# A change to a kernel

A Trainium2 kernel in raw Bass. Each change is traced through the code before it is run; then its result is given, and at the end why.

## The inputs

From the reference program:

~~~python
kernel_name = 'mk_xattn_seq_d2_seqx_r4_8bc5f0'
~~~

The reference program's inputs, by name, type and shape:

~~~text
x: float32 [16, 112, 256]
ctx_768: float32 [16, 375, 192]
L0_xattn_ln1_g: float32 [4, 256]
L0_xattn_ln1_b: float32 [4, 256]
L0_xattn_w_qkv: float32 [4, 256, 3072]
L0_xattn_w_sa_o: float32 [4, 1024, 256]
L0_xattn_b_sa_o: float32 [4, 256]
L0_xattn_ln2_g: float32 [4, 256]
L0_xattn_ln2_b: float32 [4, 256]
L0_xattn_w_q: float32 [4, 256, 1024]
L0_xattn_w_kv: float32 [4, 192, 2048]
L0_xattn_w_ca_o: float32 [4, 1024, 256]
L0_xattn_b_ca_o: float32 [4, 256]
L0_xattn_ln3_g: float32 [4, 256]
L0_xattn_ln3_b: float32 [4, 256]
L0_xattn_w_ff1: float32 [4, 256, 1024]
L0_xattn_b_ff1: float32 [4, 1024]
L0_xattn_w_ff2: float32 [4, 1024, 256]
L0_xattn_b_ff2: float32 [4, 256]
L1_xattn_W_proj: float32 [192, 256]
L1_xattn_b_proj: float32 [256]
L1_xattn_g_state: float32 [256]
L1_xattn_beta_state: float32 [256]
L1_xattn_g_input: float32 [256]
L1_xattn_beta_input: float32 [256]
L1_xattn_g_out: float32 [256]
L1_xattn_beta_out: float32 [256]
L1_xattn_W_u: float32 [512, 256]
L1_xattn_b_u: float32 [256]
L1_xattn_W_r: float32 [512, 256]
L1_xattn_b_r: float32 [256]
L1_xattn_W_n: float32 [512, 256]
L1_xattn_b_n: float32 [256]
~~~

## The kernel

This version passes the check below. Parts that the changes do not touch are left out, as marked.

~~~python
import concourse.bass as bass
from concourse import mybir
from contextlib import ExitStack
INPUTS = ['x', 'ctx_768',
          'L0_xattn_ln1_g', 'L0_xattn_ln1_b', 'L0_xattn_w_qkv', 'L0_xattn_w_sa_o', 'L0_xattn_b_sa_o',
          'L0_xattn_ln2_g', 'L0_xattn_ln2_b', 'L0_xattn_w_q', 'L0_xattn_w_kv', 'L0_xattn_w_ca_o', 'L0_xattn_b_ca_o',
          'L0_xattn_ln3_g', 'L0_xattn_ln3_b', 'L0_xattn_w_ff1', 'L0_xattn_b_ff1', 'L0_xattn_w_ff2', 'L0_xattn_b_ff2',
          'L1_xattn_W_proj', 'L1_xattn_b_proj', 'L1_xattn_g_state', 'L1_xattn_beta_state',
          'L1_xattn_g_input', 'L1_xattn_beta_input', 'L1_xattn_g_out', 'L1_xattn_beta_out',
          'L1_xattn_W_u', 'L1_xattn_b_u', 'L1_xattn_W_r', 'L1_xattn_b_r', 'L1_xattn_W_n', 'L1_xattn_b_n']
def xattn_stack_kernel(nc, x, ctx_768, ln1_g, ln1_b, w_qkv, w_sa_o, b_sa_o, ln2_g, ln2_b, w_q, w_kv, w_ca_o, b_ca_o,
                       ln3_g, ln3_b, w_ff1, b_ff1, w_ff2, b_ff2, W_proj, b_proj, g_state, beta_state,
                       g_input, beta_input, g_out, beta_out, W_u, b_u, W_r, b_r, W_n, b_n, out):
    f32 = mybir.dt.float32
    f32r = mybir.dt.float32r
    ALU = mybir.AluOpType
    ACT = mybir.ActivationFunctionType
    AX = mybir.AxisListType
    ds = bass.ds
    B, T, D = x.shape
    S, C = ctx_768.shape[1:]
    L = w_qkv.shape[0]
    INNER = w_q.shape[2]
    DH = 64
    H = INNER // DH
    HP = H // 2
    SP = S + S % 2
    KT = 3
    KC = S // KT
    CL = C - 128
    PAIRS = B // 2
    T2 = 2 * T
    BLK = 1024
    SLOTS = 4
    ROUNDS = B // 4
    SCALE = DH ** -0.5
    SCALE_OUT = float(D) ** -0.5
    EPS = 1e-5
    PHASES = 3
    SA_J, CA_J, FF_J, L1_J = 18, 38, 4, 12
    ctx = ExitStack()
    with ctx:
        def sb(name, shape, dt=f32):
            return ctx.enter_context(nc.sbuf_tensor(name, shape, dt))
        def sem(name):
            return ctx.enter_context(nc.semaphore(name))
        X = sb("X", [T, B, D])
        WH = sb("WH", [128, 8 * BLK], f32r)
        WL = sb("WL", [128, 8 * BLK], f32r)
# ... lines 50 to 60 left out
        qT = sb("qT", [128, HP, T2])
        kz = sb("kz", [128, HP, 2, T2])
        V = sb("V", [128, 2, KT * INNER])
        qhh = sb("qhh", [128, 2, 2, T], f32r)
        qzl = sb("qzl", [128, 2, 2, T], f32r)
        KS = sb("KS", [128, 2, 2, SP], f32r)
        CT = sb("CT", [128, 2, 3, SP], f32r)
        P = sb("P", [T, 2, 4 * T])
        PT = sb("PT", [128, 2, 4 * T])
# ... lines 70 to 74 left out
        nb = sb("nb", [T, 2, 4])
        O = sb("O", [128, 2, 8 * DH])
# ... lines 77 to 81 left out
        OB = sb("OB", [T, L * PHASES, D])
        hcols = sb("hcols", [128, 4])
        LNV = 2 * L + 2
        FF_V = 6 * LNV
# ... lines 86 to 105 left out
        GO = O[0:T, 0, :].rearrange("p (v d) -> p v d", v=2)
        BP = O[0:KC, 1, 0:D]
# ... lines 108 to 111 left out
        def bank(name):
            return ctx.enter_context(nc.psum_tensor(name, [128, 512], f32))
        PJ = [bank(f"proj{i}") for i in range(2)]
        SC = [bank(f"scores{i}") for i in range(2)]
        TR = [bank(f"probsT{i}") for i in range(2)]
        OA = [bank(f"attn{i}") for i in range(2)]
        ctx_banks = [(SC[0], TR[0]), (SC[1], TR[1]), (OA[0], PJ[0]), (OA[1], PJ[1])]
        ctxT = nc.dram_tensor("ctxT_scratch", (B, 128, 3 * SP), f32).ap()
# ... lines 120 to 138 left out
        def group(prefix, names, pairs=()):
            return {**{n: sem(f"{prefix}_{n}") for n in names},
                    **{n: [sem(f"{prefix}_{n}{i}") for i in range(2)] for n in pairs}}
        sa = group("sa", ["qk_ready", "v_ready", "s_ready", "nb_ready", "exp_done", "t_ready", "o_ready",
                          "ot_ready", "ot_high", "y_ready", "dve_step"], ["pj_done", "pt_done", "o_done", "y_done"])
        ca = group("ca", ["q_ready", "v_ready", "k_high", "s_ready", "nb_ready", "exp_done", "t_ready", "o_ready",
                          "ot_ready", "ot_high", "y_ready", "dve_step", "qz_done"],
                   ["pj_done", "pt_done", "o_done", "y_done", "k_ready"])
# ... lines 147 to 152 left out
        PRIME = 1
# ... lines 154 to 158 left out
            def __init__(self, eng, s, base, per):
                self.eng, self.s, self.base, self.per, self.n = eng, s, base, per, 0
            def __call__(self, ins, before_aggr=False):
                self.n += 1
                ins.then_inc(self.s, 1)
                self.eng.wait_ge(self.s, self.base + self.n)
                if before_aggr:
                    nc.vector.tensor_copy(spare[:, :], mhalf[0:T, 0:1])
            def close(self):
                assert self.n == self.per, (self.n, self.per)
        def rows_of(w, k, c0, n):
            return lambda lay, h: w[ds(lay, 1), k * 128 + 64 * h:k * 128 + 64 * h + 64, c0:c0 + n].rearrange(
                "l p n -> (l p) n")
        def tiles_of(w, k0, n=4):
            return lambda lay, h: w[ds(lay, 1), k0 * 128:(k0 + n) * 128, :].rearrange(
                "l (k p) n -> p (l k) n", p=128)[64 * h:64 * h + 64]
        def last_rows_of(w, c0, n):
            return lambda lay, h: w[ds(lay, 1), 128:128 + CL, c0:c0 + n].rearrange("l p n -> (l p) n")
        SA_BLOCKS = [(2, rows_of(w_qkv, 0, INNER, BLK)), (4, rows_of(w_qkv, 0, 2 * INNER, BLK)),
# ... lines 178 to 180 left out
        CA_BLOCKS = [(0, rows_of(w_q, 0, 0, BLK)), (1, rows_of(w_q, 1, 0, BLK)),
# ... lines 182 to 184 left out
        FF_BLOCKS = [(0, rows_of(w_ff1, 0, 0, BLK)), (1, rows_of(w_ff1, 1, 0, BLK)),
# ... lines 186 to 190 left out
        PER_LAYER = len(SA_BLOCKS) + len(CA_BLOCKS) + len(FF_BLOCKS)
        SHARED = {"sa": (2, 3, 4, 5), "ca": (14, 15), "ff": (16, 17, 18, 19)}
        LAYER_BLOCKS = SA_BLOCKS + CA_BLOCKS + FF_BLOCKS
# ... lines 194 to 208 left out
        def loads(n, lay):
            return 32 * (lay * (PER_LAYER // SLOTS) + n // SLOTS + 1)
        def split_until(n, lay):
            return PRIME + lay * (PER_LAYER // SLOTS) + n // SLOTS + 1
        def highs(n, lay):
            return 2 * (lay * PER_LAYER + n + 1)
        def wcol(blk, off, n):
            return slice(blk * BLK + off, blk * BLK + off + n)
# ... lines 217 to 219 left out
            def load_block(n, cols_n, src, done_before):
                sp.wait_ge(w_split[n % SLOTS], done_before)
                for h in (1, 0):
                    dst = stage[64 * h:64 * h + 64, n % SLOTS, 0:cols_n]
                    a = src(h)
                    if len(a.shape) == 3:
                        dst = dst.rearrange("p (k n) -> p k n", k=a.shape[1])
                    sp.dma_start(dst, a).then_inc(stage_in[n % SLOTS], 16)
# ... lines 228 to 245 left out
            def load_ctx(pair, b):
                sp.dma_start(CT[:, b, :, :].rearrange("p a s -> p (a s)").bitcast(f32),
                             ctxT[ds(2 * pair + b, 1), :, :].rearrange("o p n -> p (o n)")).then_inc(ctx_in[b], 16)
# ... lines 249 to 276 left out
        def _(pool):
# ... lines 278 to 289 left out
            def split_block(n, blk, cols_n, loaded, high, before):
                pool.wait_ge(stage_in[n % SLOTS], loaded)
                pool.wait_ge(w_split[(n - 1) % SLOTS], before)
                half = min(cols_n, BLK // 2)
                for c in range(0, cols_n, half):
                    nc.gpsimd.tensor_tensor(WH[:, wcol(blk, c, half)], stage[:, n % SLOTS, c:c + half],
                                            zeros[:, 0:half], ALU.add).then_inc(w_high, 1)
                pool.wait_ge(w_high, high)
                nc.gpsimd.tensor_tensor(WL[:, wcol(blk, 0, cols_n)], stage[:, n % SLOTS, 0:cols_n],
                                        WH[:, wcol(blk, 0, cols_n)].bitcast(f32), ALU.subtract) \
                    .then_inc(w_split[n % SLOTS], 1)
            def layer_blocks(blocks, lay, powers):
                pool.wait_ge(ln_rstd, powers)
                for n in blocks:
                    for s, v in last_use(n, lay):
                        pool.wait_ge(s, PRIME + v)
                    split_block(n, LAYER_BLOCKS[n][0], BLK, loads(n, lay), highs(n, lay),
                                split_until(n - 1, lay))
            def power(event, src, dst, ready, done, per=1):
                pool.wait_ge(ready, event)
                nc.gpsimd.tensor_tensor(dst, src, mhalf[0:T, 0:2], ALU.pow).then_inc(done, 1)
            power(1, vare[:, :], rstd[:, :], ln_var, ln_rstd)
            with pool.Fori(0, L) as lay:
# ... lines 313 to 318 left out
                with pool.Fori(0, PAIRS) as pair:
                    pool.wait_ge(w_split[13 % SLOTS], split_until(13, lay))
                    it = lay * PAIRS + pair
                    pool.wait_ge(ca["qz_done"], PRIME + it * (12 * HP))
                    pool.wait_ge(ln_rstd, lay * (PHASES * PAIRS) + PAIRS + pair + 1)
                    power(lay * (PHASES * PAIRS) + PAIRS + pair + 2, vare[:, :], rstd[:, :], ln_var, ln_rstd)
                    pool.wait_ge(ln_rstd, lay * (PHASES * PAIRS) + PAIRS + pair + 2)
                    for hp in range(2 * HP):
# ... lines 327 to 330 left out
                        if hp >= 2:
                            pool.wait_ge(ca["s_ready"], it * (2 * H) + 2 * hp - 2)
                        pool.wait_ge(ca["qz_done"], PRIME + it * (12 * HP) + 6 * hp)
                        for to in (0, 1):
                            for a in range(2):
                                r0 = 64 * (a ^ to)
                                nc.gpsimd.tensor_tensor(qhh[r0:r0 + 64, hp % 2, a, :],
                                                        qT[64 * a:64 * a + 64, h2, b * T:(b + 1) * T],
                                                        zeros[64 * a:64 * a + 64, 0:T], ALU.add).then_inc(ca["qz_done"], 1)
                        pool.wait_ge(ca["qz_done"], PRIME + it * (12 * HP) + 6 * hp + 4)
                        for a in range(2):
                            src = qT[64 * a:64 * a + 64, h2, b * T:(b + 1) * T]
                            nc.gpsimd.tensor_tensor(qzl[64 * a:64 * a + 64, hp % 2, a, :], src,
                                                    qhh[64 * a:64 * a + 64, hp % 2, a, :].bitcast(f32),
                                                    ALU.subtract).then_inc(ca["qz_done"], 1)
                with pool.Fori(0, PAIRS) as pair:
                    pool.wait_ge(ca["qz_done"], PRIME + (lay + 1) * (PAIRS * 12 * HP))
                    pool.wait_ge(ln_rstd, lay * (PHASES * PAIRS) + 2 * PAIRS + pair + 1)
                    power(lay * (PHASES * PAIRS) + 2 * PAIRS + pair + 2, vare[:, :], rstd[:, :], ln_var, ln_rstd)
# ... lines 350 to 367 left out
        def _(pe):
            def three(o, sh, sl, mh, ml, start, stop):
                nc.tensor.matmul(o, sh, mh, start=start, stop=False)
                nc.tensor.matmul(o, sh, ml, start=False, stop=False)
                return nc.tensor.matmul(o, sl, mh, start=False, stop=stop)
            def turn(o, src, n):
                return nc.tensor.transpose(o, src, ident[0:n, 0:n])
            def ln_turn(banks, event, pj=None, j=0):
                for b in range(2):
                    if pj:
                        pj(j + b)
                    pe.wait_ge(ln_xn, event * 2 + b + 1)
                    turn(banks[b][:, 0:T], xn[:, b, 0:128], T)
                    turn(banks[b][:, T:T2], xn[:, b, 128:256], T).then_inc(ln_turned, 1)
            def wait_block(n, lay):
                pe.wait_ge(w_split[n % SLOTS], split_until(n, lay))
# ... lines 384 to 400 left out
            with pe.Fori(0, L) as lay:
                git0 = lay * (PHASES * PAIRS)
                with pe.Fori(0, PAIRS) as pair:
# ... lines 404 to 412 left out
                    def pj(j):
                        pe.wait_ge(sa["pj_done"][j % 2], PRIME + pb + j // 2)
                        return PJ[j % 2]
                    def pj_out(j):
                        pe.wait_ge(sa["pj_done"][j % 2], PRIME + pb + j // 2 + 1)
# ... lines 418 to 426 left out
                    def scores(s):
                        b = s // 4
                        for c in range(2):
                            hp = 2 * (s % 4) + c
                            last = nc.tensor.matmul(SC[s % 2][0:T, c * T2:(c + 1) * T2], qT[:, hp, b * T:(b + 1) * T],
                                                    kz[:, hp, :, b * T:(b + 1) * T], start=True, stop=True)
                        last.then_inc(sa["s_ready"], 1)
# ... lines 434 to 447 left out
                    def turn_out(i, j):
                        o = pj(j)
                        pe.wait_ge(sa["o_done"][i % 2], PRIME + it * 2 + i // 2 + 1)
                        for c in range(4):
                            last = turn(o[:, c * T:(c + 1) * T], O[0:T, i % 2, c * 128:(c + 1) * 128], T)
                        last.then_inc(sa["ot_ready"], 1)
                    def project(b, cs):
                        for c in cs:
                            w = wcol(6, c * D, D)
                            last = three(SC[b][0:T, 0:D], OTh[:, 8 * b + c, :], OTl[:, 8 * b + c, :], WH[:, w], WL[:, w],
                                         c == 0, c == HP - 1)
                        return last
# ... lines 460 to 497 left out
                    turn_out(3, 17)
                    project(0, range(4, HP)).then_inc(sa["y_ready"], 1)
                    pj_out(16)
                    project(1, range(0, 4))
                    pj_out(17)
                    project(1, range(4, HP)).then_inc(sa["y_ready"], 1)
                with pe.Fori(0, PAIRS) as pair:
                    for i in range(2):
# ... lines 506 to 513 left out
                    def pj(j):
                        pe.wait_ge(ca["pj_done"][j % 2], PRIME + pb + j // 2)
                        return PJ[j % 2]
                    def pj_out(j):
                        pe.wait_ge(ca["pj_done"][j % 2], PRIME + pb + j // 2 + 1)
# ... lines 519 to 527 left out
                    def values(b, n):
                        t, c = n // 2, n % 2
                        tt = slice(t * KC, (t + 1) * KC)
                        o = pj(CA_JOBS[("v", b, n)])
                        w, wl = wcol(3, c * 512, 512), wcol(5, c * 512, 512)
                        three(o[0:KC, :], CT[:, b, 0, tt], CT[:, b, 1, tt], WH[:, w], WL[:, w], True, False)
                        nc.tensor.matmul(o[0:KC, :], CT[:, b, 2, tt], WH[:, wl], start=False, stop=False)
                        nc.tensor.matmul(o[0:KC, :], CT[:, b, 2, tt], WL[:, wl], start=False, stop=True) \
                            .then_inc(ca["v_ready"], 1)
                    def keys(hp):
                        b, h2 = hp // HP, hp % HP
                        o = pj(CA_JOBS[("k", hp)])
                        w, wl = wcol(2, h2 * 128, 128), wcol(4, h2 * 128, 128)
                        three(o[:, 0:SP], WH[:, w], WL[:, w], CT[:, b, 0, :], CT[:, b, 1, :], True, False)
                        nc.tensor.matmul(o[:, 0:SP], WH[:, wl], CT[:, b, 2, :], start=False, stop=False)
                        nc.tensor.matmul(o[:, 0:SP], WL[:, wl], CT[:, b, 2, :], start=False, stop=True) \
                            .then_inc(ca["k_ready"][b], 1)
                    def turn_out(i):
                        o = pj(CA_JOBS[("ot", i)])
                        pe.wait_ge(ca["o_done"][i % 2], PRIME + it * 2 + i // 2 + 1)
                        for c in range(4):
                            last = turn(o[:, c * T:(c + 1) * T], O[0:T, i % 2, c * 128:(c + 1) * 128], T)
                        last.then_inc(ca["ot_ready"], 1)
# ... lines 551 to 563 left out
                    def scores(h):
                        hp, a = h // 2, h % 2
                        if h < 2:
                            pe.wait_ge(ca["exp_done"], PRIME + it * (2 * H))
                            pe.wait_ge(ca["y_done"][h], PRIME + it)
                        if a == 0:
                            pe.wait_ge(ca["qz_done"], PRIME + it * (12 * HP) + 6 * hp + 6)
                            pj_out(CA_JOBS[("k", hp)])
                        nc.tensor.matmul(SC[h % 2][0:T, 0:SP], qhh[:, hp % 2, a, :], KS[:, hp % 2, a, :], start=True, stop=False)
                        nc.tensor.matmul(SC[h % 2][0:T, 0:SP], qzl[:, hp % 2, a, :], KS[:, hp % 2, a, :], start=False, stop=True) \
                            .then_inc(ca["s_ready"], 1)
                    def turn_probs(h):
                        pe.wait_ge(ca["exp_done"], PRIME + it * (2 * H) + h + 1)
                        pe.wait_ge(ca["pt_done"][h % 2], PRIME + it * H + h // 2)
                        for t in range(KT):
                            last = turn(TR[h % 2][0:KC, t * T:(t + 1) * T], P[:, h % 2, t * KC:(t + 1) * KC], T)
                        last.then_inc(ca["t_ready"], 1)
# ... lines 581 to 628 left out
                    def pj(j):
                        pe.wait_ge(ff["pj_done"][j % 2], PRIME + pb + j // 2)
                        return PJ[j % 2]
# ... lines 632 to 659 left out
            with pe.Fori(0, PAIRS) as pair:
                pb = pair * (L1_J // 2)
                def pj(j):
                    pe.wait_ge(l1["pj_done"][j % 2], PRIME + pb + j // 2)
                    return PJ[j % 2]
                def pj_out(j):
                    pe.wait_ge(l1["pj_done"][j % 2], PRIME + pb + j // 2 + 1)
# ... lines 667 to 682 left out
                def tokens(b):
                    for n, ts in enumerate(((0, 1), (2,))):
                        o = pj(5 + 2 * b + n)
                        for c, t in enumerate(ts):
                            tt = slice(t * KC, (t + 1) * KC)
                            oc = o[0:KC, c * D:(c + 1) * D]
                            w, wl = wcol(7, 0, D), wcol(0, 0, D)
                            three(oc, CT[:, b, 0, tt], CT[:, b, 1, tt], WH[:, w], WL[:, w], True, False)
                            nc.tensor.matmul(oc, CT[:, b, 2, tt], WH[:, wl], start=False, stop=False)
                            last = nc.tensor.matmul(oc, CT[:, b, 2, tt], WL[:, wl], start=False, stop=True)
                        last.then_inc(l1["tok_ready"], 1)
# ... lines 694 to 718 left out
                o_u = pj(10)
                def gate_half(o, blk, m, h, l, rows):
                    for k in range(2):
                        w = wcol(blk, (rows + k) * D + m * 128, 128)
                        last = three(o[:, m * T2:(m + 1) * T2], WH[:, w], WL[:, w], h[:, k, :], l[:, k, :],
                                     rows == 0 and k == 0, rows == 2 and k == 1)
                    return last
# ... lines 726 to 755 left out
        def _(act):
            def copy(o, i):
                return nc.scalar.activation(o, i, ACT.Copy)
            def affine_done(pj_done, base, j):
                for n in (j, j + 1):
                    act.wait_ge(pj_done[n % 2], PRIME + base + n // 2 + 1)
            def batch(i, u):
                return i * (-4) + (B - 4 + u)
            def load_raw(i, u):
                act.dma_start(craw[u], ctx_768[ds(batch(i, u), 1), :, :].rearrange("o (t p) c -> p (o t) c", p=KC)) \
                    .then_inc(ctx_raw_in[u], 16)
            def ctx_round(i, more):
                for u in range(4):
                    act.wait_ge(ctx_turned, 4 * i + u + 1)
                    act.wait_ge(ctx_stored[u], PRIME + 16 * i)
                    copy(ctx_slots[u][:, 0, 0:S], ctx_banks[u][0][:, 0:S])
                    copy(ctx_slots[u][0:CL, 2, 0:S], ctx_banks[u][1][0:CL, 0:S]).then_inc(ctx_high, 1)
                    if more:
                        load_raw(i + 1, u)
                for u in range(4):
                    act.wait_ge(ctx_split[u], PRIME + i + 1)
                    act.dma_start(ctxT[ds(batch(i, u), 1), :, :].rearrange("o p n -> p (o n)"),
                                  ctx_slots[u].rearrange("p a s -> p (a s)").bitcast(f32)).then_inc(ctx_stored[u], 16)
            for u in range(4):
                load_raw(0, u)
            act.wait_ge(first_affine, 2)
            copy(hTh[:, :, :], hTf[:, :, :]).then_inc(ln_high, 1)
            act.wait_ge(consts_set, 8)
            with act.Fori(0, ROUNDS - 1) as i:
                ctx_round(i, True)
            ctx_round(ROUNDS - 1, False)
            def split_high(blocks, lay):
                for n in blocks:
                    for s, v in last_use(n, lay):
                        act.wait_ge(s, PRIME + v)
                    act.wait_ge(stage_in[n % SLOTS], loads(n, lay))
                    act.wait_ge(w_high, highs(n - 1, lay))
                    copy(WH[:, wcol(LAYER_BLOCKS[n][0], 0, BLK)], stage[:, n % SLOTS, :]).then_inc(w_high, 2)
            with act.Fori(0, L) as lay:
                nc.scalar.activation(warm[:, :], mhalf[:, 0:1], ACT.Exp)
                split_high(SHARED["sa"], lay)
                with act.Fori(0, PAIRS) as pair:
                    it = lay * PAIRS + pair
                    pb = it * (SA_J // 2)
                    for hp in range(HP):
                        act.wait_ge(sa["qk_ready"], it * 8 + hp + 1)
                        o = PJ[hp % 2]
                        copy(qT[:, hp, :], o[:, 0:T2])
                        copy(kz[0:64, hp, 0, :], o[0:64, T2:2 * T2])
                        copy(kz[64:128, hp, 1, :], o[64:128, T2:2 * T2]).then_inc(sa["pj_done"][hp % 2], 1)
                    def out_high(i, j):
                        act.wait_ge(sa["ot_ready"], it * 4 + i + 1)
                        for u in (2, 3):
                            act.wait_ge(ctx_stored[u], PRIME + 16 * ROUNDS)
                        copy(OTh[:, 4 * i:4 * i + 4, :].rearrange("p c t -> p (c t)"), PJ[j % 2][:, 0:4 * T]) \
                            .then_inc(sa["ot_high"], 1)
                    for s in range(11):
                        if s < 8:
                            act.wait_ge(sa["nb_ready"], it * 8 + s + 1)
                            for c in range(4):
                                h = 4 * (s % 4) + c
                                last = nc.scalar.activation(P[:, s % 2, c * T:(c + 1) * T], SC[s % 2][0:T, c * T:(c + 1) * T],
                                                            ACT.Exp, bias=nb[:, s % 2, c:c + 1], scale=SCALE,
                                                            accum_out=rs[:, s // 4, h:h + 1])
                            last.then_inc(sa["exp_done"], 1)
                        if s == 3:
                            affine_done(sa["pj_done"], pb, 12)
                            copy(hTh[:, :, :], hTf[:, :, :]).then_inc(ln_high, 1)
                        if s == 5:
                            out_high(0, 14)
                        if s == 7:
                            out_high(1, 15)
                        if s == 9:
                            out_high(2, 16)
                        if s == 10:
                            out_high(3, 17)
                split_high(SHARED["ca"], lay)
                with act.Fori(0, PAIRS) as pair:
                    it = lay * PAIRS + pair
                    for q in range(4):
                        act.wait_ge(ca["q_ready"], PRIME + it * 4 + q + 1)
                        copy(qT[:, 2 * q:2 * q + 2, :].rearrange("p a t -> p (a t)"), PJ[q % 2][:, 0:2 * T2]) \
                            .then_inc(ca["pj_done"][q % 2], 1)
                    for job in CA_ORDER:
                        if job[0] == "k":
                            hp = job[1]
                            b = hp // HP
                            act.wait_ge(ca["k_ready"][b], PRIME + it * HP + hp % HP + 1)
                            for a in range(2):
                                rows = slice(64 * a, 64 * a + 64)
                                last = copy(KS[rows, hp % 2, a, :], PJ[CA_JOBS[job] % 2][rows, 0:SP])
                            last.then_inc(ca["k_high"], 1)
                        elif job[0] == "ln":
                            affine_done(ca["pj_done"], it * (CA_J // 2), CA_JOBS[job])
                            copy(hTh[:, :, :], hTf[:, :, :]).then_inc(ln_high, 1)
                        elif job[0] == "ot":
                            i = job[1]
                            act.wait_ge(ca["ot_ready"], it * 4 + i + 1)
                            copy(OTh[:, 4 * i:4 * i + 4, :].rearrange("p c t -> p (c t)"),
                                 PJ[CA_JOBS[job] % 2][:, 0:4 * T]).then_inc(ca["ot_high"], 1)
                        elif job[0] == "s":
                            h = job[1]
                            act.wait_ge(ca["nb_ready"], it * (2 * H) + h + 1)
                            nc.scalar.activation(P[:, h % 2, 0:S], SC[h % 2][0:T, 0:S], ACT.Exp,
                                                 bias=nb[:, h % 2, 0:1], scale=SCALE,
                                                 accum_out=rs[:, h // H, h % H:h % H + 1]).then_inc(ca["exp_done"], 1)
                        elif job[0] == "t":
                            h = job[1]
                            act.wait_ge(ca["t_ready"], it * (2 * H) + h + 1)
                            copy(PT[0:KC, h % 2, 0:KT * T], TR[h % 2][0:KC, 0:KT * T]).then_inc(ca["pt_done"][h % 2], 1)
                nc.scalar.activation(warm[:, :], mhalf[:, 0:1], ACT.Gelu)
                split_high(SHARED["ff"], lay)
                with act.Fori(0, PAIRS) as pair:
                    it = lay * PAIRS + pair
# ... lines 870 to 876 left out
                    act.wait_ge(ff["ln_done"], 2 * (it + 1))
                    copy(hTh[:, :, :], hTf[:, :, :]).then_inc(ln_high, 1)
            nc.scalar.activation(warm[:, :], mhalf[:, 0:1], ACT.Exp)
            with act.Fori(0, PAIRS) as pair:
                pb = pair * (L1_J // 2)
                act.wait_ge(ff["dve_step"], L * PAIRS * FF_STEPS)
                copy(xs[:, :, :], X[:, ds(2 * pair, 2), :]).then_inc(l1["xs_done"], 1)
                act.wait_ge(l1["x_ready"], pair + 1)
                copy(xT[:, :, :].rearrange("p k t -> p (k t)"), PJ[0][:, 0:2 * T2]).then_inc(l1["pj_done"][0], 1)
                for j in range(1, 5):
                    b, m = (j - 1) // 2, (j - 1) % 2
# ... lines 888 to 890 left out
                for b in range(2):
                    act.wait_ge(l1["nb_ready"], pair * 2 + b + 1)
                    nc.scalar.activation(P[:, b, 0:S], SC[b][0:T, 0:S], ACT.Exp, bias=nb[:, b, 0:1], scale=SCALE_OUT,
                                         accum_out=rs[:, b, 0:1]).then_inc(l1["exp_done"], 1)
                for b in range(2):
                    act.wait_ge(l1["t_ready"], pair * 2 + b + 1)
                    copy(PT[0:KC, b, 0:KT * T], TR[b][0:KC, 0:KT * T]).then_inc(l1["pt_done"][b], 1)
                act.wait_ge(l1["in_done"], 2 * (pair + 1))
                copy(inTh, inT).then_inc(l1["in_high"], 1)
                for n, (dst, j, c0) in enumerate(((rT, 9, 2), (uT, 10, 0))):
                    act.wait_ge(l1["g_ready"], pair * 3 + n + 1)
# ... lines 902 to 905 left out
                act.wait_ge(l1["ln_done"], 2 * (pair + 1))
                copy(hTh[:, :, :], hTf[:, :, :]).then_inc(ln_high, 1)
                act.wait_ge(l1["g_ready"], pair * 3 + 3)
                for m in range(2):
# ... lines 910 to 913 left out
        def _(dve):
            def ln_stats(step, nxt):
                for b in range(2):
                    last = nc.vector.bn_stats(bst[:, b, :], X[:, ds(2 * nxt + b, 1), :].rearrange("p o d -> p (o d)"))
                step(last, before_aggr=True)
                for b in range(2):
                    last = nc.vector.bn_aggr(mv[:, b, :], bst[:, b, :])
                step(last)
                nc.vector.tensor_scalar(vare[:, :], mv[:, :, 1], EPS, None, ALU.add).then_inc(ln_var, 1)
            def ln_norm(nxt, var_value):
                dve.wait_ge(ln_rstd, var_value)
                for b in range(2):
                    nc.vector.tensor_scalar(xn[:, b, :], X[:, ds(2 * nxt + b, 1), :].rearrange("p o d -> p (o d)"),
                                            mv[:, b, 0:1], rstd[:, b:b + 1], ALU.subtract, ALU.mult).then_inc(ln_xn, 1)
            def ln_affine_to(gcol, banks, done, event):
                for b in range(2):
                    dve.wait_ge(ln_turned, event * 2 + b + 1)
                    for k in range(2):
                        ins = nc.vector.tensor_scalar(hTf[:, k, b * T:(b + 1) * T], banks[b][:, k * T:(k + 1) * T],
                                                      pcol[:, ds(gcol + k, 1)], pcol[:, ds(gcol + LNV + k, 1)],
                                                      ALU.mult, ALU.add)
                    ins.then_inc(done[b], 1)
            def split_low(blocks, lay):
                for n in blocks:
                    c = wcol(LAYER_BLOCKS[n][0], 0, BLK)
                    dve.wait_ge(w_high, highs(n, lay))
                    nc.vector.tensor_tensor(WL[:, c], stage[:, n % SLOTS, :], WH[:, c].bitcast(f32), ALU.subtract) \
                        .then_inc(w_split[n % SLOTS], 1)
            def ln_low_part(event):
                dve.wait_ge(ln_high, event + 1)
                nc.vector.tensor_tensor(hTl[:, :, :], hTf[:, :, :], hTh[:, :, :].bitcast(f32), ALU.subtract) \
                    .then_inc(ln_low, 1)
            def negmax(step, h, src, n, scale):
                step(nc.vector.reduce_max(mx[:, h % 2, 0:n], src, AX.X))
                return nc.vector.tensor_scalar(nb[:, h % 2, 0:n], mx[:, h % 2, 0:n], -scale, None, ALU.mult)
            def normalise(step, i, s, base_step, done):
                step(nc.vector.reciprocal(rinv[:, i % 2, :], rs[:, i // 2, 8 * (i % 2):8 * (i % 2) + 8]))
                nc.vector.tensor_tensor(O[0:T, i % 2, :].rearrange("p (h d) -> p h d", h=8),
                                        OA[i % 2][0:T, :].rearrange("p (h d) -> p h d", h=8),
                                        rinv[:, i % 2, :].unsqueeze(2).broadcast_to([T, 8, DH]),
                                        ALU.mult).then_inc(done, 1)
            def out_low(i, bk, s, pj_done):
                nc.vector.tensor_tensor(OTl[:, 4 * i:4 * i + 4, :].rearrange("p c t -> p (c t)"),
                                        PJ[bk][:, 0:4 * T],
                                        OTh[:, 4 * i:4 * i + 4, :].rearrange("p c t -> p (c t)").bitcast(f32),
                                        ALU.subtract).then_inc(pj_done[bk], 1)
            def residual(step, bt, y, slot, read, added):
                xb = X[:, ds(bt, 1), :].rearrange("p o d -> p (o d)")
                nc.vector.tensor_tensor(xb, y[0:T, 0:D], xb, ALU.add).then_inc(read, 1)
                dve.wait_ge(read, PRIME + added)
                step(nc.vector.tensor_tensor(xb, xb, OB[:, ds(slot, 1), :].rearrange("p o d -> p (o d)"), ALU.add))
# ... lines 965 to 976 left out
            with dve.Fori(0, ROUNDS) as i:
                for u, c in enumerate(ctx_slots):
                    dve.wait_ge(ctx_high, 4 * i + u + 1)
                    nc.vector.tensor_tensor(c[:, 1, 0:S], ctx_banks[u][0][:, 0:S], c[:, 0, 0:S].bitcast(f32), ALU.subtract)
                    nc.vector.tensor_tensor(c[CL:2 * CL, 2, 0:S], ctx_banks[u][1][0:CL, 0:S],
                                            c[0:CL, 2, 0:S].bitcast(f32), ALU.subtract).then_inc(ctx_split[u], 1)
            with dve.Fori(0, L) as lay:
                split_low(SHARED["sa"], lay)
                with dve.Fori(0, PAIRS) as pair:
                    it = lay * PAIRS + pair
                    event = lay * (PHASES * PAIRS) + pair + 1
                    nxt = (pair + 1) % PAIRS
                    gcol = 2 * lay + (pair + 1) // PAIRS * (2 * LNV)
                    step = Steps(dve, sa["dve_step"], it * SA_STEPS, SA_STEPS)
                    def sa_negmax(s):
                        dve.wait_ge(sa["s_ready"], it * 8 + s + 1)
                        negmax(step, s, SC[s % 2][0:T, 0:4 * T].rearrange("p (c t) -> p c t", c=4), 4, SCALE) \
                            .then_inc(sa["nb_ready"], 1)
                    ln_stats(step, nxt)
                    ln_norm(nxt, event + 1)
                    for s in range(2):
                        sa_negmax(s)
                    for n in range(4):
                        j = 8 + n
                        dve.wait_ge(sa["v_ready"], PRIME + it * 4 + n + 1)
                        nc.vector.tensor_copy(V[0:T, n // 2, (n % 2) * 512:(n % 2) * 512 + 512], PJ[j % 2][0:T, :]) \
# ... lines 1003 to 1030 left out
                with dve.Fori(0, PAIRS) as pair:
# ... lines 1032 to 1036 left out
                    ln_stats(step, nxt)
                    ln_norm(nxt, event + 1)
                    for job in CA_ORDER:
                        bk = CA_JOBS.get(job, 0) % 2
                        if job[0] == "v":
                            b, n = job[1], job[2]
                            dve.wait_ge(ca["v_ready"], PRIME + it * 12 + 6 * b + n + 1)
                            vc = (n // 2) * INNER + (n % 2) * 512
                            nc.vector.tensor_copy(V[0:KC, b, vc:vc + 512], PJ[bk][0:KC, :]).then_inc(ca["pj_done"][bk], 1)
                        elif job[0] == "k":
                            hp = job[1]
                            dve.wait_ge(ca["k_high"], it * (2 * HP) + hp + 1)
                            for a in range(2):
                                rows, other = slice(64 * a, 64 * a + 64), slice(64 - 64 * a, 128 - 64 * a)
                                last = nc.vector.tensor_tensor(KS[other, hp % 2, a, :], PJ[bk][rows, 0:SP],
                                                               KS[rows, hp % 2, a, :].bitcast(f32), ALU.subtract)
                            last.then_inc(ca["pj_done"][bk], 1)
                        elif job[0] == "s":
                            h = job[1]
                            dve.wait_ge(ca["s_ready"], it * (2 * H) + h + 1)
                            negmax(step, h, SC[h % 2][0:T, 0:S], 1, SCALE).then_inc(ca["nb_ready"], 1)
                        elif job[0] == "ln":
                            b0 = CA_JOBS[job] % 2
                            ln_affine_to(gcol, (PJ[b0], PJ[1 - b0]), (ca["pj_done"][b0], ca["pj_done"][1 - b0]), event)
                        elif job[0] == "lnlow":
                            ln_low_part(event)
                        elif job[0] == "pv" and job[1] % 8 == 7:
                            i = job[1] // 8
                            dve.wait_ge(ca["o_ready"], it * 4 + i + 1)
                            normalise(step, i, 0, 0, ca["o_done"][i % 2])
# ... lines 1067 to 1074 left out
                with dve.Fori(0, PAIRS) as pair:
# ... lines 1076 to 1081 left out
                    for q in range(4):
                        dve.wait_ge(ff["pj_done"][q % 2], PRIME + it * (FF_J // 2) + q // 2 + 1)
                        step(nc.vector.tensor_copy(Gh[:, 2 * q:2 * q + 2, :], Gf[:, 2 * q:2 * q + 2, :]))
                        nc.vector.tensor_tensor(Gl[:, 2 * q:2 * q + 2, :], Gf[:, 2 * q:2 * q + 2, :],
                                                Gh[:, 2 * q:2 * q + 2, :].bitcast(f32), ALU.subtract).then_inc(ff["g_split"], 1)
                        if q == 0:
                            ln_norm(nxt, event + 1)
# ... lines 1089 to 1094 left out
            with dve.Fori(0, PAIRS) as pair:
# ... lines 1096 to 1098 left out
                for b in range(2):
# ... lines 1100 to 1105 left out
                    if b == 0:
                        for h in range(2):
                            dve.wait_ge(l1["s_ready"], pair * 2 + h + 1)
                            negmax(step, h, SC[h][0:T, 0:S], 1, SCALE_OUT).then_inc(l1["nb_ready"], 1)
                ln_stats(step, (pair + 1) % PAIRS)
                ln_norm((pair + 1) % PAIRS, event + 1)
# ... lines 1112 to 1119 left out
                for b in range(2):
                    nc.vector.tensor_scalar(routed[:, b, :], routed[:, b, :], mv[:, b, 0:1], rstd[:, b:b + 1],
                                            ALU.subtract, ALU.mult).then_inc(l1["norm"], 1)
                for b in range(2):
                    dve.wait_ge(l1["in_ready"], pair * 2 + b + 1)
# ... lines 1125 to 1128 left out
                dve.wait_ge(l1["in_high"], pair + 1)
                nc.vector.tensor_tensor(inTl, inT, inTh.bitcast(f32), ALU.subtract).then_inc(l1["in_low"], 1)
                pb = pair * (L1_J // 2)
                dve.wait_ge(l1["pj_done"][1], PRIME + pb + 9 // 2 + 1)
                step(nc.vector.tensor_scalar(rT, rT, 0.5, 0.5, ALU.mult, ALU.add))
                step(nc.vector.tensor_tensor(rp, rT, hTf[:, :, :], ALU.mult))
                step(nc.vector.tensor_copy(rph, rp))
                nc.vector.tensor_tensor(rpl, rp, rph.bitcast(f32), ALU.subtract).then_inc(l1["rp_split"], 1)
                dve.wait_ge(l1["pj_done"][0], PRIME + pb + 10 // 2 + 1)
                step(nc.vector.tensor_scalar(uT, uT, 0.5, 0.5, ALU.mult, ALU.add))
# ... lines 1139 to 1151 left out
                dve.wait_ge(l1["rstd"], pair * 2 + 2)
                for b in range(2):
                    step(nc.vector.tensor_scalar(yn[:, b, :], yn[:, b, :], mv[:, b, 0:1], rstd[:, b:b + 1],
                                                 ALU.subtract, ALU.mult))
                    step(nc.vector.tensor_tensor(yn[:, b, :], yn[:, b, :], GO[:, 0, :], ALU.mult))
                    dve.wait_ge(l1["y_stored"], PRIME + pair * 32)
                    nc.vector.tensor_tensor(y[:, b, :], yn[:, b, :], GO[:, 1, :], ALU.add).then_inc(l1["y_done"], 1)
                step.close()
def _ca_order():
    order = [("k", 0), ("v", 0, 0), ("v", 0, 1), ("k", 1), ("s", 0), ("s", 1)] + [("v", 0, n) for n in range(2, 6)]
    for s in range(2, 35):
        if s % 2 == 0 and s // 2 + 1 < 16:
            order.append(("k", s // 2 + 1))
        if s - 2 < 32:
            order.append(("t", s - 2))
        if s < 32:
            order.append(("s", s))
        if 0 <= s - 3:
            order.append(("pv", s - 3))
        if 4 <= s < 10:
            order.append(("v", 1, s - 4))
        order += {12: [("ot", 0)], 13: [("otlow", 0)], 20: [("ot", 1)], 21: [("otlow", 1)], 22: [("ln",)],
                  24: [("lnlow",)], 28: [("ot", 2)], 29: [("otlow", 2)], 32: [("y", 0, (0, 1))]}.get(s, [])
    return order + [("y", 0, (2, 3)), ("ot", 3), ("otlow", 3), ("y", 0, (4, 5, 6, 7)), ("y", 1, (0, 1, 2, 3)),
                    ("y", 1, (4, 5, 6, 7))]
def _ca_jobs(order):
    at, n = {}, 4
    for job in order:
        if job[0] in ("v", "k", "ot"):
            at[job] = n
            n += 1
        if job[0] == "ln":
            at[job] = n
            n += 2
    assert n == 38, n
    return at
CA_ORDER = _ca_order()
CA_JOBS = _ca_jobs(CA_ORDER)
SA_STEPS, CA_STEPS_DVE, FF_STEPS, L1_STEPS = 16, 40, 8, 26
PARAM_DMAS = 1 + 6 + 2 + 1 + 6 + 3
def kernel(**inputs):
    import numpy as np
    import concourse.bacc as bacc
    from concourse.bass_utils import run_bass_kernel_spmd
    nc = bacc.Bacc("TRN2", target_bir_lowering=False, num_devices=1)
    arrays, args = {}, []
    for name in INPUTS:
        a = np.ascontiguousarray(inputs[name])
        arrays[name] = a
        args.append(nc.dram_tensor(name, a.shape, mybir.dt.from_np(a.dtype), kind="ExternalInput").ap())
    shape = inputs['x'].shape
    args.append(nc.dram_tensor("out", shape, mybir.dt.float32, kind="ExternalOutput").ap())
    xattn_stack_kernel(nc, *args)
    r = run_bass_kernel_spmd(nc, [arrays], core_ids=[0])
    return r.results[0]["out"]
~~~

## The check

Each version is built for the chip and then run in the instruction-level simulator with its race detector on. The run must end, and the outputs must be finite and agree with the reference within bounds. A version can fail by a data race, a semaphore race, a deadlock, NaN or inf, wrong values, a read of memory that it has not written, or a refusal by the build. The simulator fills memory that was never written with NaN and refuses most reads of bytes that still belong to an earlier tile.

## Change 1, to the kernel above

~~~diff
--- before.py
+++ after.py
@@ -800,7 +800,7 @@
                     for hp in range(HP):
                         act.wait_ge(sa["qk_ready"], it * 8 + hp + 1)
                         o = PJ[hp % 2]
-                        copy(qT[:, hp, :], o[:, 0:T2])
+                        nc.scalar.activation(qT[:, hp, :], o[:, 0:T2], ACT.Copy, scale=-SCALE)
                         copy(kz[0:64, hp, 0, :], o[0:64, T2:2 * T2])
                         copy(kz[64:128, hp, 1, :], o[64:128, T2:2 * T2]).then_inc(sa["pj_done"][hp % 2], 1)
                     def out_high(i, j):
@@ -815,7 +815,7 @@
                             for c in range(4):
                                 h = 4 * (s % 4) + c
                                 last = nc.scalar.activation(P[:, s % 2, c * T:(c + 1) * T], SC[s % 2][0:T, c * T:(c + 1) * T],
-                                                            ACT.Exp, bias=nb[:, s % 2, c:c + 1], scale=SCALE,
+                                                            ACT.Exp, bias=nb[:, s % 2, c:c + 1], scale=-1.0,
                                                             accum_out=rs[:, s // 4, h:h + 1])
                             last.then_inc(sa["exp_done"], 1)
                         if s == 3:
@@ -834,17 +834,16 @@
                     it = lay * PAIRS + pair
                     for q in range(4):
                         act.wait_ge(ca["q_ready"], PRIME + it * 4 + q + 1)
-                        copy(qT[:, 2 * q:2 * q + 2, :].rearrange("p a t -> p (a t)"), PJ[q % 2][:, 0:2 * T2]) \
+                        nc.scalar.activation(qT[:, 2 * q:2 * q + 2, :].rearrange("p a t -> p (a t)"),
+                                             PJ[q % 2][:, 0:2 * T2], ACT.Copy, scale=-SCALE) \
                             .then_inc(ca["pj_done"][q % 2], 1)
                     for job in CA_ORDER:
-                        if job[0] == "k":
-                            hp = job[1]
+                        if job[0] == "k_high":
+                            hp, a = job[1:]
                             b = hp // HP
                             act.wait_ge(ca["k_ready"][b], PRIME + it * HP + hp % HP + 1)
-                            for a in range(2):
-                                rows = slice(64 * a, 64 * a + 64)
-                                last = copy(KS[rows, hp % 2, a, :], PJ[CA_JOBS[job] % 2][rows, 0:SP])
-                            last.then_inc(ca["k_high"], 1)
+                            copy(KS[64 * a:64 * a + 64, hp % 2, a, :], PJ[CA_JOBS[("k", hp)] % 2][64 * a:64 * a + 64, 0:SP]) \
+                                .then_inc(ca["k_high"], 1)
                         elif job[0] == "ln":
                             affine_done(ca["pj_done"], it * (CA_J // 2), CA_JOBS[job])
                             copy(hTh[:, :, :], hTf[:, :, :]).then_inc(ln_high, 1)
@@ -857,7 +856,7 @@
                             h = job[1]
                             act.wait_ge(ca["nb_ready"], it * (2 * H) + h + 1)
                             nc.scalar.activation(P[:, h % 2, 0:S], SC[h % 2][0:T, 0:S], ACT.Exp,
-                                                 bias=nb[:, h % 2, 0:1], scale=SCALE,
+                                                 bias=nb[:, h % 2, 0:1], scale=-1.0,
                                                  accum_out=rs[:, h // H, h % H:h % H + 1]).then_inc(ca["exp_done"], 1)
                         elif job[0] == "t":
                             h = job[1]
@@ -943,6 +942,8 @@
                 dve.wait_ge(ln_high, event + 1)
                 nc.vector.tensor_tensor(hTl[:, :, :], hTf[:, :, :], hTh[:, :, :].bitcast(f32), ALU.subtract) \
                     .then_inc(ln_low, 1)
+            def least(h, src, n):
+                return nc.vector.tensor_reduce(nb[:, h % 2, 0:n], src, AX.X, ALU.min)
             def negmax(step, h, src, n, scale):
                 step(nc.vector.reduce_max(mx[:, h % 2, 0:n], src, AX.X))
                 return nc.vector.tensor_scalar(nb[:, h % 2, 0:n], mx[:, h % 2, 0:n], -scale, None, ALU.mult)
@@ -990,7 +991,7 @@
                     step = Steps(dve, sa["dve_step"], it * SA_STEPS, SA_STEPS)
                     def sa_negmax(s):
                         dve.wait_ge(sa["s_ready"], it * 8 + s + 1)
-                        negmax(step, s, SC[s % 2][0:T, 0:4 * T].rearrange("p (c t) -> p c t", c=4), 4, SCALE) \
+                        least(s, SC[s % 2][0:T, 0:4 * T].rearrange("p (c t) -> p c t", c=4), 4) \
                             .then_inc(sa["nb_ready"], 1)
                     ln_stats(step, nxt)
                     ln_norm(nxt, event + 1)
@@ -1043,18 +1044,19 @@
                             dve.wait_ge(ca["v_ready"], PRIME + it * 12 + 6 * b + n + 1)
                             vc = (n // 2) * INNER + (n % 2) * 512
                             nc.vector.tensor_copy(V[0:KC, b, vc:vc + 512], PJ[bk][0:KC, :]).then_inc(ca["pj_done"][bk], 1)
-                        elif job[0] == "k":
-                            hp = job[1]
-                            dve.wait_ge(ca["k_high"], it * (2 * HP) + hp + 1)
-                            for a in range(2):
-                                rows, other = slice(64 * a, 64 * a + 64), slice(64 - 64 * a, 128 - 64 * a)
-                                last = nc.vector.tensor_tensor(KS[other, hp % 2, a, :], PJ[bk][rows, 0:SP],
-                                                               KS[rows, hp % 2, a, :].bitcast(f32), ALU.subtract)
-                            last.then_inc(ca["pj_done"][bk], 1)
+                        elif job[0] == "k_low":
+                            hp, a = job[1:]
+                            bk = CA_JOBS[("k", hp)] % 2
+                            dve.wait_ge(ca["k_high"], it * (4 * HP) + 2 * hp + a + 1)
+                            rows, other = slice(64 * a, 64 * a + 64), slice(64 - 64 * a, 128 - 64 * a)
+                            last = nc.vector.tensor_tensor(KS[other, hp % 2, a, :], PJ[bk][rows, 0:SP],
+                                                           KS[rows, hp % 2, a, :].bitcast(f32), ALU.subtract)
+                            if a == 1:
+                                last.then_inc(ca["pj_done"][bk], 1)
                         elif job[0] == "s":
                             h = job[1]
                             dve.wait_ge(ca["s_ready"], it * (2 * H) + h + 1)
-                            negmax(step, h, SC[h % 2][0:T, 0:S], 1, SCALE).then_inc(ca["nb_ready"], 1)
+                            least(h, SC[h % 2][0:T, 0:S], 1).then_inc(ca["nb_ready"], 1)
                         elif job[0] == "ln":
                             b0 = CA_JOBS[job] % 2
                             ln_affine_to(gcol, (PJ[b0], PJ[1 - b0]), (ca["pj_done"][b0], ca["pj_done"][1 - b0]), event)
@@ -1158,20 +1160,26 @@
                     nc.vector.tensor_tensor(y[:, b, :], yn[:, b, :], GO[:, 1, :], ALU.add).then_inc(l1["y_done"], 1)
                 step.close()
 def _ca_order():
-    order = [("k", 0), ("v", 0, 0), ("v", 0, 1), ("k", 1), ("s", 0), ("s", 1)] + [("v", 0, n) for n in range(2, 6)]
+    def parts(hp, a):
+        return [("k_high", hp, a)], [("k_low", hp, a)]
+    whole = lambda hp: [("k", hp), ("k_high", hp, 0), ("k_high", hp, 1), ("k_low", hp, 0), ("k_low", hp, 1)]
+    order = whole(0) + [("v", 0, 0), ("v", 0, 1)] + whole(1) + [("s", 0), ("s", 1)] + [("v", 0, n) for n in range(2, 6)]
     for s in range(2, 35):
         if s % 2 == 0 and s // 2 + 1 < 16:
             order.append(("k", s // 2 + 1))
+        high, low = parts(s // 2 + 1, s % 2) if s // 2 + 1 < 16 else ([], [])
         if s - 2 < 32:
             order.append(("t", s - 2))
+        order += high
         if s < 32:
             order.append(("s", s))
+        order += low
         if 0 <= s - 3:
             order.append(("pv", s - 3))
         if 4 <= s < 10:
             order.append(("v", 1, s - 4))
-        order += {12: [("ot", 0)], 13: [("otlow", 0)], 20: [("ot", 1)], 21: [("otlow", 1)], 22: [("ln",)],
-                  24: [("lnlow",)], 28: [("ot", 2)], 29: [("otlow", 2)], 32: [("y", 0, (0, 1))]}.get(s, [])
+        order += {12: [("ot", 0)], 13: [("otlow", 0)], 20: [("ot", 1)], 21: [("otlow", 1)], 31: [("ln",)],
+                  33: [("lnlow",)], 28: [("ot", 2)], 29: [("otlow", 2)], 32: [("y", 0, (0, 1))]}.get(s, [])
     return order + [("y", 0, (2, 3)), ("ot", 3), ("otlow", 3), ("y", 0, (4, 5, 6, 7)), ("y", 1, (0, 1, 2, 3)),
                     ("y", 1, (4, 5, 6, 7))]
 def _ca_jobs(order):
@@ -1187,7 +1195,7 @@
     return at
 CA_ORDER = _ca_order()
 CA_JOBS = _ca_jobs(CA_ORDER)
-SA_STEPS, CA_STEPS_DVE, FF_STEPS, L1_STEPS = 16, 40, 8, 26
+SA_STEPS, CA_STEPS_DVE, FF_STEPS, L1_STEPS = 8, 8, 8, 26
 PARAM_DMAS = 1 + 6 + 2 + 1 + 6 + 3
 def kernel(**inputs):
     import numpy as np
~~~

### Trace

1. The hunks, in order.
 - SA q evacuation: `qT[:, hp, :]` is now written with `scale=-SCALE`. It reads PJ[hp % 2].
 - SA Exp: `scale=-1.0`, reading SC and nb.
 - CA q evacuation: `qT` is scaled by -SCALE from PJ[q % 2].
 - ACT "k" becomes "k_high" (hp, a), with one `ca["k_high"]` increment per half.
 - CA Exp: `scale=-1.0`.
 - New `least`: a min reduction straight into nb, with no mx and no step. It is used in SA and CA.
 - DVE "k" becomes "k_low" (hp, a). It waits `it*(4*HP) + 2*hp + a + 1`, and pj_done is raised only for a == 1.
 - `_ca_order`: halves spread over s and s+1; "ln" moves 22→31 and "lnlow" 24→33.
 - SA_STEPS goes 16→8 and CA_STEPS_DVE 40→8.

2. Arithmetic. SCALE = 64**-0.5 = 0.125, so -SCALE is an exact power of two. SC now holds -0.125·q·k. The minimum over it is -(max of 0.125·q·k), which is what `-scale` times the max gave before. Exp computes exp(-1.0·SC + nb) = exp(0.125·q·k - max). In CA, `qhh` and `qzl` are both split from the scaled qT, so high plus low still sums to the scaled q. L1 still pairs `negmax(..., SCALE_OUT)` with `scale=SCALE_OUT`. Values agree.

3. Operand legality. Does a Copy ACTIVATE take a scale? The Trainium skill's page "ScalarE: Activation LUTs" gives out = func(scale*in + bias), with scale an immediate. The min reduction reads one PSUM input, [T,4,T] to [T,4] in SA and [T,S] to [T,1] in CA, the same shapes reduce_max had. The positional order (out, in, axis, op) is the builder's; the Trainium skill does not say. No printed line contradicts it.

4. Can `least` overwrite nb while Exp still reads it? In CA, DVE writes nb[h % 2] after `s_ready` ≥ it*32 + h + 1. PE issues "t" h-2 ahead of "s" h, and turn_probs(h-2) waits exp_done ≥ PRIME + it*32 + h - 1, which is the Exp of head h-2. For h = 2 that is Exp 0, and for h = 31 it is Exp 29. For h < 2, `pe.wait_ge(ca["exp_done"], PRIME + it * (2 * H))` covers the previous pair. In SA the wait before `scores(s)` lies in left-out lines. SC[s % 2] is itself read by that same Exp, so the bank needs the order already. mx was the only buffer the removed step protected.

5. Step counts. SA: ln_stats has 2 steps, normalise has 4 (i = 0..3), residual has 2 (b = 0, 1), total 8. The removed steps are 8 negmax: 16 - 8 = 8. CA: 2 + 4 + 2 = 8, and 40 - 32 = 8. `close` asserts this at build. The base `it * SA_STEPS` scales with it. Agreement.

6. Do the removed step waits expose another DVE dependence? rinv: reciprocal still waits its own step before its reader. mv and bst: the two ln_stats steps remain. vare to rstd goes through ln_var and ln_rstd. The hTf write to the hTl read passes through pj_done, ACT's `affine_done`, then ln_high. k_low reads KS rows that ACT wrote, under k_high. The X steps of residual remain. Nothing printed leaned on a negmax step alone.

7. k_high counts. H = 16, HP = 8, since the order runs 32 heads and 16 hp. ACT adds 2 per hp, so 32 = 4*HP per pair. hp = 0: DVE waits 1 and 2. hp = 7: 15 and 16. hp = 15: 31 and 32. Next pair: base 32. ACT's order is (hp,0), (hp,1) everywhere, as is DVE's, so every wait names its own increment.

8. Does each half appear once? whole(0) and whole(1) give hp 0 and 1. s = 2,3 gives hp 2 halves 0,1; s = 16,17 gives hp 9; s = 28,29 gives hp 15; s ≥ 30 gives hp 16 or more, cut to empty lists. Complete.

9. Can k_high overwrite KS that PE still reads? At s = 2, ACT writes KS[·, 0, 0]; its last reader is scores(0). ACT has already run Exp 0 and 1, whose nb_ready follows s_ready of those heads. At s = 16, hp = 9 writes KS slot 1, read by heads 14 and 15, and Exp 15 is already past. For s = 17, half 1, likewise. Across pairs, hp 0 and 1 follow every Exp of the former pair. k_low writes the opposite rows of the same (slot, a) and waits for k_high, so it inherits the order.

10. Overlap of halves. DVE k_low(hp,0) now may run while ACT does k_high(hp,1). KS: DVE writes rows 64:128 of a = 0 and reads rows 0:64 of a = 0; ACT writes rows 64:128 of a = 1. These are disjoint bytes. PSUM: both read one PJ bank, DVE on rows 0:64 and ACT on rows 64:128. Is that a bank conflict? The Trainium skill's PSUM page makes the hazard bank × 32-partition quadrant and measured different quadrants of one bank as clean. Rows 0:64 are quadrants 0-1 and 64:128 are quadrants 2-3. No conflict by that rule.

11. Release of the bank. Only a = 1 raises pj_done, and its wait of 2*hp+2 covers both ACT reads. DVE's FIFO puts k_low(hp,0) earlier. PE's `pj_out(CA_JOBS[("k", hp)])` before head 2hp waits for it; for hp = 3 the last half is at s = 5 and head 6 comes at s = 6.

12. Job numbers: k0=4, v=5,6, k1=7, v=8..11, k2=12, k3=13, v=14,15, k4=16, v=17,18, k5=19, v=20,21, k6=22, k7=23, ot0=24, k8..k10=25..27, k11=28, ot1=29, k12..k15=30..33, ot2=34, ln=35,36, ot3=37. Total 38, so the assert holds.

13. Does a later release stall a bank user? Job 15 (v(1,1), s = 5) needs job 13 (k3), whose k_low(3,1) sits at s = 5 ahead of "v" on DVE. Job 14 needs 12, released at s = 3. Job 18 (s = 7) needs 16, released earlier in s = 7. Job 24 (s = 12) needs 22 (k6, s = 11). Job 29 (s = 20) needs 27 (s = 19). Job 34 (s = 28) needs 32 (k14, s = 27). Jobs 35, 36 (s = 31) need 33 and 34, both released at s = 29. Job 37 needs 35. No cycle, and increments per bank stay in job order.

14. Moved ln. `CA_JOBS[("ln",)]` = 35, odd as the former 31, so b0 = 1. ACT's affine_done waits bank 1 for 17+1 and bank 0 for 18+1, exactly jobs 35 and 36. DVE's affine waits ln_turned, which PE issues after pv 28; that needs ACT's "t" 28 at s = 30, before ACT's own "ln". xn is written before the whole order and next overwritten only after ln_turned. hTh and hTl are rewritten only after this pair's q matmuls. Acyclic.

15. Left out: PE's dispatch over CA_ORDER, attend, last_use, project and DVE's "otlow" and "y" branches. Whether PE ignores the new job names cannot be read; the printed ACT and DVE chains test each name explicitly.

16. Weighing: no fault was found on printed lines. The riskiest new access is DVE's read of PJ rows 0:64 beside ACT's read of rows 64:128 in the same bank, closed by the quadrant split in `rows` and by `2 * hp + a + 1`. The remaining doubts are the reduction's argument order and the unseen dispatch. The forecast is a pass.

Verdict before the run: it passes the check (chance of passing: 80 in 100).

### Result

The version passed the check.

## Why change 1 passed

A near version deadlocked:

~~~text
DeadlockException: Deadlock detected!
simulate(): machine quiescent with 11 timeline(s) still parked — deadlock:
  Core 0: PE waits for ACT, ACT waits for DVE, DVE waits for PE.
  The program has branches, so an instruction said to be still to come may never run.
  Core 0: PE is stuck at I-2172 (RegisterAlu, just before kernel.py:374): ca_pj_done0 (Sem167) is 16 and must be >= 17. ACT I-3232 (Activation, kernel.py:837) adds 1 on each pass of its loop, and ACT is stuck in that loop at I-3463; 18 more instructions would add to it.
[cut]
~~~

From that version to this one:

~~~diff
--- before.py
+++ after.py
@@ -1179,6 +1179,6 @@
         if 4 <= s < 10:
             order.append(("v", 1, s - 4))
-        order += {12: [("ot", 0)], 13: [("otlow", 0)], 20: [("ot", 1)], 21: [("otlow", 1)], 22: [("ln",)],
-                  24: [("lnlow",)], 28: [("ot", 2)], 29: [("otlow", 2)], 32: [("y", 0, (0, 1))]}.get(s, [])
+        order += {12: [("ot", 0)], 13: [("otlow", 0)], 20: [("ot", 1)], 21: [("otlow", 1)], 31: [("ln",)],
+                  33: [("lnlow",)], 28: [("ot", 2)], 29: [("otlow", 2)], 32: [("y", 0, (0, 1))]}.get(s, [])
     return order + [("y", 0, (2, 3)), ("ot", 3), ("otlow", 3), ("y", 0, (4, 5, 6, 7)), ("y", 1, (0, 1, 2, 3)),
                     ("y", 1, (4, 5, 6, 7))]
~~~

From hp = 2 on, the change spreads each K evacuation over two trips. There `k_low(hp, 1)`, the only half that raises `pj_done`, now comes one s later than `("k", hp)`. An "ln" job takes two consecutive banks and blocks DVE in `ln_affine_to` until PE has filled both. Every earlier job in those banks must therefore be released before "ln" in the shared order.

At `31: [("ln",)]` the jobs are 35 and 36. Their predecessors are 33 (k15, last half at s = 29) and 34 (`("ot", 2)`, with `("otlow", 2)` at s = 29), so both are free.

In the near version "ln" stands at s = 22, with jobs 31 and 32. Bank 0 still holds job 30 (k12), whose second half is at s = 23. `pj(32)` needs PRIME + 16 = 17. Jobs 0, 2, ..., 28 give 15 releases, plus PRIME 16, which are the message's values. PE waits there; DVE likely waits for the second `ln_turned`, ACT in `affine_done`, and both `k_high(12, 1)` and `k_low(12, 1)` stand behind those waits. The named ACT Activation adds to the same semaphore but is not the missing release.

The kernel before change 1 also had "ln" at s = 22, protected because its "k" job evacuated both halves before it. The rule comes from the code; the message confirms the count.

The trace in hindsight. The forecast was right. Step 13 decided it: jobs 35 and 36 need 33 and 34, "both released at s = 29". Recounted, this holds. It did not remark that the old place, s = 22, would have closed a cycle through job 30. Step 14 is false in its values: "waits bank 1 for 17+1 and bank 0 for 18+1" leaves out PRIME. In the first pair the waits are 19 and 20, and the jobs matched are still 35 and 36. Step 5's counts rested partly on left-out calls of `normalise` and `residual`; the build's assert in `close` settles them. The pass also settles, for the build and simulator, step 3's argument order and step 15's unseen PE dispatch. The chip was not run.

To carry over. When a buffer's release is split and moved later in a shared job order, check each job that blocks the releasing engine on a refill of that same bank: the previous holder's last part must stand before it in that order.
